# A change to a kernel

A Trainium2 kernel in Tile. Each change is traced through the code before it is run; then its result is given, and at the end why.

## The inputs

From the reference program:

~~~python
kernel_name = 'mk_cond_resid_d1_seqx_r4_d36b50'
def setup_inputs(seed: int=0):
    np.random.seed(seed)
    _w = jnp.asarray
    def _rec_inputs():
        import jax
        import jax.numpy as jnp
        _rk = jax.random.key(seed)
        x = -0.0005207 + 1.001 * jax.random.normal(jax.random.fold_in(_rk, 1), (8, 512, 256), jnp.float32)
        _lenS = 512 - jax.random.randint(jax.random.fold_in(_rk, 7), (8,), 0, max(1, 512 // 4) + 1, jnp.int32)
        _lenS2 = 512 - jax.random.randint(jax.random.fold_in(_rk, 8), (8,), 0, max(1, 512 // 4) + 1, jnp.int32)
        fside_Bx8_0 = jax.random.uniform(jax.random.fold_in(_rk, 11), (8, 8), jnp.float32, 0.0, 0.556406)
        condB_sharedgateprob = jax.random.uniform(jax.random.fold_in(_rk, 12), (8,), jnp.float32, 0.0, 0.794948)
        return (x, fside_Bx8_0, condB_sharedgateprob)
    x, fside_Bx8_0, condB_sharedgateprob = _rec_inputs()
    def _L0_cond_setup():
        import jax, jax.numpy as jnp
        import numpy as np
        E, B, S, D, F = (8, 2, 256, 256, 1024)
        key = jax.random.key(seed)
        ks = jax.random.split(key, 9)
        sc_d = 1.0 / np.sqrt(D)
        sc_f = 1.0 / np.sqrt(F)
        hidden_states = jax.random.normal(ks[0], (B, S, D), dtype=jnp.float32)
        gating_probs = jax.nn.softmax(jax.random.normal(ks[1], (B, E), dtype=jnp.float32), axis=-1)
        shared_gate_prob = jax.nn.sigmoid(jax.random.normal(ks[2], (B, 1), dtype=jnp.float32))
        Wg = jax.random.normal(ks[3], (E, D, F), dtype=jnp.float32) * sc_d
        Wu = jax.random.normal(ks[4], (E, D, F), dtype=jnp.float32) * sc_d
        Wd = jax.random.normal(ks[5], (E, F, D), dtype=jnp.float32) * sc_f
        Sg = jax.random.normal(ks[6], (D, F), dtype=jnp.float32) * sc_d
        Su = jax.random.normal(ks[7], (D, F), dtype=jnp.float32) * sc_d
        Sd = jax.random.normal(ks[8], (F, D), dtype=jnp.float32) * sc_f
        return {'hidden_states': hidden_states, 'gating_probs': gating_probs, 'shared_gate_prob': shared_gate_prob, 'Wg': Wg, 'Wu': Wu, 'Wd': Wd, 'Sg': Sg, 'Su': Su, 'Sd': Sd}
    _L0_cond_all = _L0_cond_setup()
    _L0_cond_in = {k: v for k, v in _L0_cond_all.items() if k in ('Wg', 'Wu', 'Wd', 'Sg', 'Su', 'Sd')}
    del _L0_cond_all
    return {'x': x, 'fside_Bx8_0': fside_Bx8_0, 'condB_sharedgateprob': condB_sharedgateprob, 'L0_cond_Wg': _L0_cond_in['Wg'], 'L0_cond_Wu': _L0_cond_in['Wu'], 'L0_cond_Wd': _L0_cond_in['Wd'], 'L0_cond_Sg': _L0_cond_in['Sg'], 'L0_cond_Su': _L0_cond_in['Su'], 'L0_cond_Sd': _L0_cond_in['Sd']}
~~~

## The kernel

This version passes the check below.

~~~python
from contextlib import ExitStack
import concourse.bass as bass
import concourse.tile as tile
from concourse import mybir
from concourse.bass import ts
from concourse.masks import make_identity
from concourse._compat import with_exitstack
F32 = mybir.dt.float32
AF = mybir.ActivationFunctionType
ALU = mybir.AluOpType
PSUM = bass.MemoryType.PSUM
@with_exitstack
def kernel_body(
    ctx: ExitStack,
    tc: tile.TileContext,
    x: bass.AP,
    gates: bass.AP,
    shared_gate: bass.AP,
    Wg: bass.AP,
    Wu: bass.AP,
    Wd: bass.AP,
    Sg: bass.AP,
    Su: bass.AP,
    Sd: bass.AP,
    out: bass.AP,
):
    nc = tc.nc
    B, S, D = x.shape
    E, _, F = Wg.shape
    P = 128
    HS = S // 2
    NT = S // P
    NE = E + 1
    NR = 4
    NH = B // NR
    C8 = (0.0, 0.5, -0.5, 1.0, -1.0, 2.0, -2.0, 4.0)
    CD = (0.0, 1.0, -1.0, 2.0)
    const = ctx.enter_context(tc.tile_pool(name="const", bufs=1))
    wpool = ctx.enter_context(tc.tile_pool(name="w", bufs=5))
    upool = ctx.enter_context(tc.tile_pool(name="u", bufs=4))
    fpool = ctx.enter_context(tc.tile_pool(name="wf", bufs=4))
    xpool = ctx.enter_context(tc.tile_pool(name="x4", bufs=4))
    vpool = ctx.enter_context(tc.tile_pool(name="v", bufs=3))
    pdpool = ctx.enter_context(tc.tile_pool(name="pd", bufs=4))
    hpool = ctx.enter_context(tc.tile_pool(name="h", bufs=5))
    sumpool = ctx.enter_context(tc.tile_pool(name="sum", bufs=9))
    tpool = ctx.enter_context(tc.tile_pool(name="t", bufs=1))
    apool = ctx.enter_context(tc.tile_pool(name="ap", bufs=1))
    vspool = ctx.enter_context(tc.tile_pool(name="vs", bufs=5))
    spool = ctx.enter_context(tc.tile_pool(name="s", bufs=3))
    dpool = ctx.enter_context(tc.tile_pool(name="d", bufs=5))
    udpool = ctx.enter_context(tc.tile_pool(name="ud", bufs=2))
    iopool = ctx.enter_context(tc.tile_pool(name="io", bufs=2))
    dram = ctx.enter_context(
        tc.tile_pool(name="dram", bufs=1, space=bass.MemoryType.DRAM)
    )
    ps_g = ctx.enter_context(tc.tile_pool(name="ps_g", bufs=3, space=PSUM))
    ps_o = ctx.enter_context(tc.tile_pool(name="ps_o", bufs=1, space=PSUM))
    ps_s = ctx.enter_context(tc.tile_pool(name="ps_s", bufs=1, space=PSUM))
    ident = const.tile([P, P], F32, name="ident")
    make_identity(nc, ident)
    gp = nc.gpsimd
    ve = nc.vector
    paced = [False]
    def behind_in_order(ins, name):
        tc.add_manual_dep(
            ins.ins, name,
            mybir.DependencyInfo(
                mybir.DependencyClass.NoSync, mybir.DependencyReason.DATA
            ),
        )
    def transfer(to, at):
        ins = nc.sync.dma_start(to, at)
        if paced[0]:
            traced = reversed(nc.cur_bb.bb.instructions)
            product = next(i for i in traced if i.engine == mybir.EngineType.PE)
            behind_in_order(ins, product.name)
    def mm(to, w, b, start):
        nc.tensor.matmul(to, w, b, start=start, stop=True, skip_group_check=True)
    def weights(e):
        return (Wg[e], Wu[e], Wd[e]) if e < E else (Sg, Su, Sd)
    coef = const.tile([P, NE, B], F32, name="coef")
    gt = const.tile([P, B, E], F32, name="gt")
    sgt = const.tile([P, B], F32, name="sgt")
    def load_gates():
        nc.scalar.dma_start(
            gt.rearrange("p b e -> p (b e)"),
            gates.rearrange("b e -> (b e)").partition_broadcast(P),
        )
        nc.scalar.dma_start(sgt, shared_gate.partition_broadcast(P))
    def make_coef():
        rest = const.tile([P, B], F32, name="rest")
        gp.tensor_scalar(rest, sgt, -1.0, 1.0, ALU.mult, ALU.add)
        for e in range(E):
            gp.tensor_tensor(coef[:, e, :], gt[:, :, e], rest, ALU.mult)
        gp.tensor_copy(coef[:, E, :], sgt)
    def new_po(name):
        return ps_o.tile([P, S], F32, tag="po", name=name)
    def new_stage(name):
        return ps_s.tile([P, S], F32, tag="st", name=name)
    def new_g(m, name):
        return ps_g.tile([P, S], F32, tag=f"g{m}", name=name)
    def touch_banks():
        banks = [
            pool.tile([P, S], F32, tag=tag, name=f"touch{tag}{k}")
            for pool, tag, n in (
                (ps_g, "g0", 3), (ps_g, "g1", 3), (ps_o, "po", 1), (ps_s, "st", 1)
            )
            for k in range(n)
        ]
        zero = spool.tile([P, 2 * S], mybir.dt.bfloat16, tag="sg", name="zero")[:, :S]
        ve.memset(zero, 0.0)
        warm = const.tile([P, 1], F32, name="warm")
        nc.scalar.activation(warm, ident[:, 0:1], AF.Silu)
        for bank in banks:
            nc.tensor.matmul(bank, zero[:, 0:P], zero, start=True, stop=True)
    hub_dram, form_dram = {}, {}
    hub = {}
    def dram_tile(name, shape):
        return dram.tile(shape, F32, tag=name, name=name)
    def first_rows(rows):
        for b in range(NR):
            pool = xpool if b < 2 else iopool
            xv = hub[b] = pool.tile(
                [P, 2, S], F32, tag="x4" if b < 2 else "io", name=f"xv{b}_0"
            )
            for k in (1, 0):
                pt = (new_po if k else new_stage)(f"ptx{b}_{k}")
                at = pt.rearrange("d (l t h) -> d t h l", l=4, h=32)
                for t in range(NT):
                    nc.tensor.transpose(at[:, t], rows[b][:, t, ts(k, P)], ident)
                if k == 1:
                    nc.scalar.copy(xv[:, 1], pt)
                    continue
                for s in range(2):
                    c = C8[2 * b + s]
                    if c == 0.0:
                        ve.tensor_copy(xv[:, 0, ts(s, HS)], pt[:, ts(s, HS)])
                    else:
                        ve.scalar_tensor_tensor(
                            xv[:, 0, ts(s, HS)], xv[:, 1, ts(s, HS)], -c,
                            pt[:, ts(s, HS)], ALU.mult, ALU.add,
                        )
            to = hub_dram[0, b] = dram_tile(f"xd0_{b}", [P, 2, S])
            transfer(to, xv)
            yield
    class Unit:
        pass
    units = []
    for h in range(NH):
        for e in range(NE):
            u = Unit()
            u.n, u.h, u.e = len(units), h, e
            u.opens, u.closes = e == 0, e == NE - 1
            u.name = f"{h}_{e}"
            u.WR, u.WD, u.Pt, u.Dt, u.rows, u.cols, u.HB, u.X = ({} for _ in range(8))
            u.UD, u.V, u.S = {}, {}, {}
            units.append(u)
    def half(t, s):
        return t[:, ts(s, HS)]
    def load_weights(u, b):
        t = u.WR[b] = wpool.tile([P, 2, 2, 2, P], F32, tag="w", name=f"w{u.name}_{b}")
        for m in range(2):
            transfer(
                t[:, m].rearrange("p k j f -> p k (j f)"),
                weights(u.e)[m][:, ts(b, 2 * P)].rearrange("(k p) f -> p k f", p=P),
            )
    def make_at(u, b):
        t = u.WR[b]
        first = 1 if C8[2 * b] == 0.0 else 0
        st = new_stage(f"at{u.name}_{b}").rearrange("p (m j f) -> p m j f", m=2, j=2)
        for j in range(first, 2):
            nc.scalar.mul(st[:, :, j], t[:, :, 0, j], C8[2 * b + j])
        ve.tensor_tensor(
            t[:, :, 1, first:], st[:, :, first:], t[:, :, 1, first:], ALU.add
        )
    def load_d(u, b):
        t = u.WD[b] = dpool.tile([P, 2, D], F32, tag="wd", name=f"wd{u.name}_{b}")
        transfer(
            t,
            weights(u.e)[2][2 * b * P : (2 * b + 2) * P].rearrange("(c p) d -> p c d", p=P),
        )
        if CD[b] != 0.0:
            ve.scalar_tensor_tensor(
                t[:, :, P:], t[:, :, :P], CD[b], t[:, :, P:], ALU.mult, ALU.add
            )
    def form_d(u, b, b2):
        made = u.UD[b, b2] = udpool.tile(
            [P, 2, 3, P], F32, tag="ud", name=f"ud{u.name}_{b}{b2}"
        )
        U = made[:, :, 0]
        gp.tensor_tensor(U, u.WD[b][:, :, P:], u.WD[b2][:, :, P:], ALU.subtract)
        d = CD[b] - CD[b2]
        if d != 1.0:
            gp.tensor_scalar(U, U, 1.0 / d, 0.0, ALU.mult, ALU.add)
        for r, row in enumerate((b, b2)):
            gp.tensor_tensor(made[:, :, 1 + r], U, u.WD[row][:, :, :P], ALU.subtract)
    accs = [{} for _ in range(NH)]
    def tile_of(h, key):
        accs[h][key] = apool.tile(
            [P, S], F32, tag=f"acc{key[0]}{key[1]}", name=f"acc{key[0]}{key[1]}_{h}"
        )
        return accs[h][key]
    def put(h, key, bank, s):
        acc = accs[h]
        if key not in acc:
            if s == 1.0:
                nc.scalar.copy(tile_of(h, key), bank)
            else:
                nc.scalar.mul(tile_of(h, key), bank, s)
        elif s == 1.0:
            ve.tensor_add(acc[key], bank, acc[key])
        elif s == -1.0:
            ve.tensor_sub(acc[key], acc[key], bank)
        else:
            ve.scalar_tensor_tensor(acc[key], bank, s, acc[key], ALU.mult, ALU.add)
    class Task:
        def __init__(self, u, kind, b, b2=None, k=None):
            self.u, self.kind, self.b, self.b2, self.k = u, kind, b, b2, k
            self.name = f"{kind}{b}{'' if b2 is None else b2}{'' if k is None else k}_{u.name}"
            self.bank, self.other = {}, {}
            if kind == "C":
                self.i, self.js = 2 * b + k, (2 * b2, 2 * b2 + 1)
                self.key = b, b2, k
            elif kind == "S":
                self.i, self.js = 2 * b, (2 * b + 1,)
                self.key = b, b, 0
            self.w = P * len(self.js) if kind != "H" else 0
        def load(self):
            u = self.u
            if self.kind == "H":
                if u.n:
                    t = self.xv = xpool.tile([P, 2, S], F32, tag="x4", name=f"xv{self.name}")
                    transfer(t, hub_dram[u.h, self.b])
                else:
                    self.xv = hub[self.b]
                return
            n = len(self.js)
            self.v = vpool.tile([P, n, HS], F32, tag="v", name=f"v{self.name}")
            self.vb = xpool.tile([P, 2, n, HS], F32, tag="x4", name=f"vb{self.name}")
            if (u.h, self.key) in form_dram:
                at = form_dram[u.h, self.key]
                transfer(self.v, at[:, 0])
                transfer(self.vb, at[:, 1:3])
                return
            xi, xj = hub[self.b], hub[self.js[0] // 2]
            si = self.i % 2
            vi, Bi = half(xi[:, 0], si), half(xi[:, 1], si)
            if n == 2:
                ve.tensor_tensor(
                    self.v, vi.unsqueeze(1).to_broadcast([P, 2, HS]),
                    xj[:, 0].rearrange("p (j s) -> p j s", j=2), ALU.subtract,
                )
            else:
                ve.tensor_tensor(self.v[:, 0], vi, half(xj[:, 0], 1), ALU.subtract)
            for q, j in enumerate(self.js):
                d = C8[self.i] - C8[j]
                ve.scalar_tensor_tensor(
                    self.vb[:, 0, q], half(xj[:, 1], j % 2), d, self.v[:, q],
                    ALU.mult, ALU.add,
                )
                ve.scalar_tensor_tensor(
                    self.vb[:, 1, q], Bi, -d, self.v[:, q], ALU.mult, ALU.subtract
                )
            at = form_dram[u.h, self.key] = dram_tile(
                f"xf{u.h}_{''.join(map(str, self.key))}", [P, 3, n, HS]
            )
            transfer(at[:, 0], self.v)
            transfer(at[:, 1:3], self.vb)
        def form_u(self):
            u, n = self.u, len(self.js)
            at_i = u.WR[self.b][:, :, 1, self.i % 2]
            t = self.U = upool.tile([P, 2, n, P], F32, tag="u", name=f"u{self.name}")
            st = new_stage(f"su{self.name}").rearrange("p (q m f) -> p m q f", m=2, q=2)
            for q, j in enumerate(self.js):
                d = C8[self.i] - C8[j]
                if d == 1.0:
                    nc.scalar.copy(st[:, :, q], at_i)
                else:
                    nc.scalar.mul(st[:, :, q], at_i, 1.0 / d)
            for q, j in enumerate(self.js):
                d = C8[self.i] - C8[j]
                at_j = u.WR[j // 2][:, :, 1, j % 2]
                ve.scalar_tensor_tensor(
                    t[:, :, q], at_j, -1.0 / d, st[:, :, q], ALU.mult, ALU.add
                )
        def form_w(self, r):
            u, n = self.u, len(self.js)
            if n == 1:
                if r == 0:
                    t = self.Ws = fpool.tile([P, 2, 2, P], F32, tag="wf", name=f"w{self.name}")
                    gp.tensor_tensor(
                        t, self.U.to_broadcast([P, 2, 2, P]),
                        u.WR[self.b][:, :, 0], ALU.subtract,
                    )
                    self.W = t[:, :, 0:1], t[:, :, 1:2]
                return
            if r == 0:
                self.W = []
            t = fpool.tile([P, 2, 2, P], F32, tag="wf", name=f"w{self.name}_{r}")
            a_i = u.WR[self.b][:, :, 0, self.i % 2].unsqueeze(2).to_broadcast([P, 2, 2, P])
            gp.tensor_tensor(
                t, self.U, a_i if r == 0 else u.WR[self.b2][:, :, 0], ALU.subtract
            )
            self.W.append(t)
        def seed(self, m):
            if self.kind == "H":
                return
            u = self.u
            if self.kind == "S":
                if m == 0:
                    return
                bank = self.bank[0] = new_g(1, f"b{self.name}")
                p = u.Pt[self.b]
                bank = bank.rearrange("p (m s) -> p m s", m=2)
                nc.scalar.copy(bank, p[:, :, HS:])
                ve.tensor_sub(bank, bank, p[:, :, :HS])
                return
            bank = self.bank[m] = new_g(m, f"b{self.name}_{m}")
            nc.scalar.copy(bank, u.Pt[self.b2][:, m])
            pi = u.Pt[self.b][:, m, ts(self.k, HS)]
            bank = bank.rearrange("p (j s) -> p j s", j=2)
            ve.tensor_sub(bank, bank, pi.unsqueeze(1).to_broadcast([P, 2, HS]))
        def stage1(self, m):
            u = self.u
            if self.kind == "H":
                t, xv = u.WR[self.b], self.xv
                bank = self.bank[m] = new_g(m, f"b{self.name}_{m}")
                for j in range(2):
                    mm(half(bank, j), t[:, m, 0, j], half(xv[:, 0], j), j == 0)
                if m == 0:
                    u.Pt[self.b] = pdpool.tile([P, 2, S], F32, tag="P", name=f"P{self.name}")
                    u.Dt[self.b] = pdpool.tile([P, 2, S], F32, tag="D", name=f"D{self.name}")
                nc.scalar.copy(u.Pt[self.b][:, m], bank)
            elif self.kind == "S":
                if m:
                    return
                bank = self.bank[0]
                for n in range(2):
                    mm(half(bank, n), self.U[:, n, 0], self.v[:, 0], False)
            else:
                bank = self.bank[m]
                for q in range(2):
                    mm(half(bank, q), self.U[:, m, q], self.v[:, q], False)
        def take(self, m):
            if self.kind == "C":
                other = self.other[m] = new_g(m, f"o{self.name}_{m}")
                ve.tensor_sub(other, self.u.Dt[self.b2][:, m], self.bank[m])
            elif self.kind == "S" and m:
                bank, other = self.bank[0], self.other[0]
                ve.tensor_sub(
                    other.rearrange("p (m s) -> p m s", m=2),
                    self.u.Dt[self.b][:, :, HS:],
                    bank.rearrange("p (m s) -> p m s", m=2),
                )
        def silu(self, bank):
            s = spool.tile([P, S], F32, tag="sg", name=f"sg{self.name}_{nc.next_id() if False else len(sgs)}")
            sgs.append(0)
            nc.scalar.activation(s, bank, AF.Silu)
            return s
        def feature(self, to, s, row, bank):
            b = NR * self.u.h + row
            ve.scalar_tensor_tensor(
                to, s, coef[:, self.u.e, b : b + 1], bank, ALU.mult, ALU.mult
            )
        def stage2(self, m, r):
            u, b, b2 = self.u, self.b, self.b2
            if self.kind == "H":
                if r:
                    return
                t, xv, bank = u.WR[b], self.xv, self.bank[m]
                for j in range(2):
                    mm(half(bank, j), t[:, m, 1, j], half(xv[:, 1], j), False)
                if m == 0:
                    self.sg = self.silu(bank)
                else:
                    R = u.rows[b] = sumpool.tile([P, 2, S], F32, tag="sum", name=f"r{b}_{u.name}")
                    diag = R.rearrange("p e (h s) -> p (e h) s", h=2)[:, 0:4:3]
                    self.feature(
                        diag, self.sg.rearrange("p (h s) -> p h s", h=2), b,
                        bank.rearrange("p (h s) -> p h s", h=2),
                    )
                nc.scalar.copy(u.Dt[b][:, m], bank)
            elif self.kind == "S":
                if m == 0:
                    return
                bank = self.other[0] if r == 0 else self.bank[0]
                for n in range(2):
                    mm(half(bank, n), self.W[r][:, n, 0], self.vb[:, r, 0], False)
                if r == 1:
                    as2 = bank.rearrange("p (m s) -> p m s", m=2)
                    ve.tensor_add(as2, as2, u.Dt[b][:, :, :HS])
                s = spool.tile([P, S], F32, tag="sg", name=f"sg{self.name}_{r}")[:, :HS]
                nc.scalar.activation(s, half(bank, 0), AF.Silu)
                R = u.rows[b]
                self.feature(half(R[:, r], 1 - r), s, b, half(bank, 1))
            else:
                bank = self.other[m] if r == 0 else self.bank[m]
                for q in range(2):
                    mm(half(bank, q), self.W[r][:, m, q], self.vb[:, r, q], False)
                if r == 1:
                    as2 = bank.rearrange("p (j s) -> p j s", j=2)
                    ve.tensor_add(
                        as2, as2,
                        u.Dt[b][:, m, ts(self.k, HS)].unsqueeze(1).to_broadcast([P, 2, HS]),
                    )
                if m == 0:
                    s = spool.tile([P, S], F32, tag="sg", name=f"sg{self.name}_{r}")
                    nc.scalar.activation(s, bank, AF.Silu)
                    self.other["s", r] = s
                    return
                s = self.other["s", r]
                for key in ((b, b2), (b2, b)):
                    if key not in u.HB:
                        u.HB[key] = hpool.tile(
                            [P, 2, S], F32, tag="h", name=f"h{key[0]}{key[1]}_{u.name}"
                        )
                if r == 0:
                    self.feature(u.HB[b, b2][:, self.k], s, b2, bank)
                else:
                    self.feature(
                        u.HB[b2, b][:, :, ts(self.k, HS)],
                        s.rearrange("p (j s) -> p j s", j=2), b,
                        bank.rearrange("p (j s) -> p j s", j=2),
                    )
        def finish(self):
            u, b, b2 = self.u, self.b, self.b2
            if self.kind != "C" or self.k == 0:
                return
            t = u.X[b, b2] = tpool.tile([P, 2, S], F32, tag="t", name=f"X{b}{b2}_{u.name}")
            for q in range(2):
                st = new_stage(f"sx{b}{b2}{q}_{u.name}")
                nc.scalar.copy(st, u.HB[b2, b][:, q])
                ve.tensor_sub(t[:, q], st, u.HB[b, b2][:, q])
            for what in (("c", b2, (b, b2)), ("c", b, (b2, b)), ("r", b, (b, b2)), ("r", b2, (b2, b))):
                sums.append((u, *what))
    sgs = []
    sums = []
    def add_sum():
        u, which, n, at = sums.pop(0)
        if which == "r":
            gp.tensor_tensor(u.rows[n], u.rows[n], u.HB[at], ALU.add)
            return
        first = n not in u.cols
        if first:
            u.cols[n] = sumpool.tile([P, 2, S], F32, tag="sum", name=f"c{n}_{u.name}")
        gp.tensor_tensor(
            u.cols[n], u.rows[n] if first else u.cols[n], u.HB[at], ALU.add
        )
    def flush_sums(u, n):
        while any(w is u and k == n for w, _, k, _ in sums):
            add_sum()
    kept = {}
    def keep(u, key):
        kept[u.h, key] = dram_tile(f"kept{u.h}{key[0]}{key[1]}", [P, S])
        transfer(kept[u.h, key], accs[u.h][key])
    def carried_dram(u, name, b, b2):
        key = u.h, (name, b, b2)
        if key not in kept:
            kept[key] = dram_tile(f"k{u.h}{name}{b}{b2}", [P, S])
        return kept[key]
    def load_carried(u, name, b, b2):
        t = u.V[name, b, b2] = vspool.tile(
            [P, S], F32, tag="vs", name=f"{name}{b}{b2}_{u.name}"
        )
        if not u.opens:
            transfer(t, carried_dram(u, name, b, b2))
    late = []
    def close_late():
        while late:
            V, b, b2 = late.pop(0)
            acc = accs[-1]
            gp.tensor_tensor(acc["b", b2], acc["b", b2], V, ALU.subtract)
            gp.tensor_tensor(acc["b", b], acc["b", b], V, ALU.add)
    def last(u):
        return u.closes and u.h + 1 == NH
    def pair(u, b, b2):
        d = CD[b] - CD[b2]
        bank = {}
        def fill(name):
            bank[name] = new_po(f"{name}{b}{b2}_{u.name}")
            if not u.opens:
                nc.scalar.copy(bank[name], u.V[name, b, b2])
        def products(name, form, at):
            o, t = bank[name], u.V[name, b, b2]
            for n in range(2):
                mm(o, u.UD[b, b2][:, n, form], at()[:, n], u.opens and n == 0)
            if not last(u):
                nc.scalar.copy(t, o)
                transfer(carried_dram(u, name, b, b2), t)
            elif name == "R":
                put(u.h, ("B", b2), o, d)
                nc.scalar.copy(t, o)
            elif name == "S":
                put(u.h, ("B", b), o, -d)
                ve.tensor_sub(u.V["R", b, b2], u.V["R", b, b2], o)
            else:
                ve.tensor_add(u.V["R", b, b2], o, u.V["R", b, b2])
                late.append((u.V["R", b, b2], b, b2))
        groups = (
            ("R", 1, lambda: u.HB[b, b2]), ("S", 2, lambda: u.HB[b2, b]),
            ("T", 0, lambda: u.X[b, b2]),
        )
        return [
            (lambda n=n: fill(n), lambda n=n, f=f, at=at: products(n, f, at))
            for n, f, at in groups
        ]
    def row_sums(u, b):
        key, acc, bank = ("b", b), accs[u.h], {}
        def fill():
            close_late()
            flush_sums(u, b)
            bank["p"] = new_po(f"p{b}_{u.name}")
            bank["full"] = key in acc
            if bank["full"]:
                nc.scalar.copy(bank["p"], acc[key])
        def first():
            po, full = bank["p"], bank["full"]
            for n in range(2):
                mm(po, u.WD[b][:, n, :P], u.rows[b][:, n], not full and n == 0)
            nc.scalar.copy(acc[key] if full else tile_of(u.h, key), po)
            if u.closes and not last(u):
                keep(u, key)
        def second():
            po, full = bank["q"], bank["fullB"]
            for n in range(2):
                mm(po, u.WD[b][:, n, P:], u.cols[b][:, n], not full and n == 0)
            key = "B", b
            nc.scalar.copy(acc[key] if full else tile_of(u.h, key), po)
            if u.closes and not last(u):
                keep(u, ("B", b))
        def fill_q():
            key = "B", b
            bank["q"] = new_po(f"q{b}_{u.name}")
            bank["fullB"] = key in acc
            if key in acc:
                nc.scalar.copy(bank["q"], acc[key])
        return [(fill, first), (fill_q, second)]
    def squares(a, b, q):
        return a[b].rearrange("s (k q d) -> q s k d", k=2, d=32)[q]
    def load_turned(to, b):
        at = x[b].rearrange("(c r t) d -> r t c d", r=32, t=NT)
        for k in (1, 0):
            for q in range(4):
                yield transfer(
                    to[:, k].rearrange("p (t c d) -> p t c d", t=NT, d=32)[ts(q, 32)],
                    at[:, :, :, ts(4 * k + q, 32)],
                )
    def io_tile(name):
        return iopool.tile([P, 2, S], F32, tag="io", name=name)
    def prepare(h):
        for b in range(NR):
            to = hub_dram[h, b] = dram_tile(f"xd{h}_{b}", [P, 2, S])
            rows, both = io_tile(f"xin{b}_{h}"), io_tile(f"xt{b}_{h}")
            yield from load_turned(rows, NR * h + b)
            yield
            yield
            for k in (1, 0):
                ve.transpose(both[:, k], rows[:, k])
                yield
            for s in range(2):
                c = C8[2 * b + s]
                if c != 0.0:
                    ve.scalar_tensor_tensor(
                        both[:, 0, ts(s, HS)], both[:, 1, ts(s, HS)], -c,
                        both[:, 0, ts(s, HS)], ALU.mult, ALU.add,
                    )
                yield
            transfer(to, both)
            yield
        for b in range(NR):
            t = io_tile(f"sf{b}_{h}")
            transfer(t, hub_dram[h, b])
            yield
            yield
            d = C8[2 * b] - C8[2 * b + 1]
            v = t[:, 0, 0:HS]
            gp.tensor_tensor(v, v, t[:, 0, HS:], ALU.subtract)
            nc.scalar.mul(t[:, 1, HS:], t[:, 1, HS:], d)
            nc.scalar.mul(t[:, 1, :HS], t[:, 1, :HS], -d)
            yield
            gp.tensor_tensor(t[:, 1, HS:], t[:, 1, HS:], v, ALU.add)
            gp.tensor_tensor(t[:, 1, :HS], t[:, 1, :HS], v, ALU.subtract)
            yield
            to = form_dram[h, (b, b, 0)] = dram_tile(f"xf{h}_{b}{b}0", [P, 3, 1, HS])
            for n, at in enumerate((v, t[:, 1, HS:], t[:, 1, :HS])):
                transfer(to[:, n, 0], at)
            yield
        for b, b2 in PAIRS:
            for k in range(2):
                i, js = 2 * b + k, (2 * b2, 2 * b2 + 1)
                ti, tj = io_tile(f"fi{b}{b2}{k}_{h}"), io_tile(f"fj{b}{b2}{k}_{h}")
                transfer(tj, hub_dram[h, b2])
                for n in range(2):
                    transfer(
                        ti[:, :, ts(n, HS)], hub_dram[h, b][:, :, ts(k, HS)]
                    )
                yield
                yield
                v = ti[:, 0]
                gp.tensor_tensor(v, v, tj[:, 0], ALU.subtract)
                for q, j in enumerate(js):
                    d = C8[i] - C8[j]
                    nc.scalar.mul(half(tj[:, 1], q), half(tj[:, 1], q), d)
                    nc.scalar.mul(half(ti[:, 1], q), half(ti[:, 1], q), -d)
                yield
                gp.tensor_tensor(tj[:, 1], tj[:, 1], v, ALU.add)
                yield
                gp.tensor_tensor(ti[:, 1], ti[:, 1], v, ALU.subtract)
                yield
                to = form_dram[h, (b, b2, k)] = dram_tile(f"xf{h}_{b}{b2}{k}", [P, 3, 2, HS])
                for n, at in enumerate((v, tj[:, 1], ti[:, 1])):
                    transfer(to[:, n], at.rearrange("p (j s) -> p j s", j=2))
                yield
    def close_rows(h):
        for i in range(NR):
            y = io_tile(f"y{i}_{h}")
            for r in range(2):
                transfer(y[:, r], kept[h, ("bB"[r], i)])
            yield
            for b, b2 in PAIRS:
                if i not in (b, b2):
                    continue
                s, d = 1.0 if i == b else -1.0, CD[b] - CD[b2]
                vs = io_tile(f"vs{i}_{b}{b2}_{h}")
                transfer(vs[:, 0], kept[h, ("T", b, b2)])
                transfer(vs[:, 1], kept[h, ("S", b, b2)])
                yield
                yield
                ve.tensor_sub(vs[:, 0], vs[:, 0], vs[:, 1])
                yield
                if i == b:
                    ve.scalar_tensor_tensor(
                        y[:, 1], vs[:, 1], -d, y[:, 1], ALU.mult, ALU.add
                    )
                    yield
                transfer(vs[:, 1], kept[h, ("R", b, b2)])
                yield
                yield
                ve.tensor_add(vs[:, 0], vs[:, 0], vs[:, 1])
                yield
                if i == b2:
                    ve.scalar_tensor_tensor(
                        y[:, 1], vs[:, 1], d, y[:, 1], ALU.mult, ALU.add
                    )
                    yield
                ve.scalar_tensor_tensor(y[:, 0], vs[:, 0], s, y[:, 0], ALU.mult, ALU.add)
                yield
            if CD[i] != 0.0:
                ve.scalar_tensor_tensor(
                    y[:, 1], y[:, 0], -CD[i], y[:, 1], ALU.mult, ALU.add
                )
                yield
            t = io_tile(f"to{i}_{h}")
            for r in range(2):
                ve.transpose(t[:, r], y[:, r])
                yield
            xr = y.rearrange("p a (c d) -> p (a c) d", d=32).rearrange(
                "p (c k) d -> p c k d", k=2
            )
            for q in range(4):
                transfer(xr[ts(q, 32)], squares(x, NR * h + i, q))
                yield
            yield
            for r in range(2):
                gp.tensor_tensor(
                    xr[:, :, r], t[:, r].rearrange("p (c d) -> p c d", d=32), xr[:, :, r],
                    ALU.add,
                )
                yield
            for q in range(4):
                transfer(squares(out, NR * h + i, q), xr[ts(q, 32)])
                yield
    def load_back(b):
        t = hpool.tile([P, NT, D], F32, tag="h", name=f"back{b}")
        transfer(t, x[NR * (NH - 1) + b].rearrange("(p t) d -> p t d", t=NT))
        return t
    def turn_back(b, back):
        acc = accs[-1]
        if CD[b] != 0.0:
            put(NH - 1, ("B", b), acc["b", b], -CD[b])
        for c in range(2):
            bank = new_g(c, f"row{b}_{c}")
            rows = bank.rearrange("p (t d) -> p t d", t=2)
            for n, (t, r) in enumerate(((0, 0), (1, 0), (0, 1), (1, 1))):
                nc.tensor.matmul(
                    rows[:, t, ts(r, P)], acc["bB"[r], b][:, ts(2 * c + t, P)], ident,
                    start=n == 0, stop=True, is_transpose=True, skip_group_check=True,
                )
            ve.tensor_add(back[:, 2 * c : 2 * c + 2], rows, back[:, 2 * c : 2 * c + 2])
            at = out[NR * (NH - 1) + b].rearrange("(p t) d -> p t d", t=NT)
            transfer(at[:, 2 * c : 2 * c + 2], back[:, 2 * c : 2 * c + 2])
        yield
    PAIRS = ((0, 1), (0, 2), (1, 2), (0, 3), (1, 3), (2, 3))
    def unit_tasks(u, nxt):
        for what in "01a H2 01b S2 02a 02b 12a H3 12b S3 03a 03b +H0 13a +S0 13b +H1 23a +S1 23b".split():
            at = u
            if what[0] == "+":
                at, what = nxt, what[1:]
                if at is None:
                    continue
            if what[0] in "HS":
                yield Task(at, what[0], int(what[1]))
            else:
                yield Task(at, "C", int(what[0]), int(what[1]), "ab".index(what[2]))
    tasks = [Task(units[0], k, b) for k, b in (("H", 0), ("H", 1), ("S", 0), ("S", 1))]
    for u in units:
        nxt = units[u.n + 1] if u.n + 1 < len(units) else None
        tasks += unit_tasks(u, nxt)
    place = {t.name: n for n, t in enumerate(tasks)}
    LOAD, FORM = 2, 2
    before, form_at = {}, {}
    def at_step(n, what):
        before.setdefault(max(n, 0), []).append(what)
    for n, t in enumerate(tasks):
        u = t.u
        if t.kind == "H":
            at_step(n - 6, lambda u=u, t=t: load_weights(u, t.b))
            at_step(n - 3, lambda u=u, t=t: make_at(u, t.b))
        at_step(n - LOAD, t.load)
        if t.kind != "H":
            form_at.setdefault(max(n - FORM, 0), []).append(t.form_u)
            at_step(n, lambda t=t: t.form_w(0))
            at_step(n, lambda t=t: t.form_w(1))
    DOWN = {
        4: "01", 5: "01", 6: "01", 8: "02", 9: "02 02", 10: "12", 11: "12", 12: "12",
        13: "03", 14: "03", 15: "03", 16: "r0 r0", 17: "13", 18: "13 13", 19: "r1", 20: "r1 23",
        21: "23 23", 23: "r2 r2", 27: "r3 r3",
    }
    FORM_D = {(0, 1): 2, (0, 2): 6, (1, 2): 8, (0, 3): 11, (1, 3): 15, (2, 3): 18}
    LOAD_D = (-5, -3, 1, 4)
    down_at = {}
    for u in units:
        base = place[f"C010_{u.name}"]
        streams = {}
        for what in ("r0", "r1", "r2", "r3", "01", "02", "12", "03", "13", "23"):
            streams[what] = (
                row_sums(u, int(what[1])) if what[0] == "r"
                else pair(u, int(what[0]), int(what[1]))
            )
        for n, groups in DOWN.items():
            for w in groups.split():
                down_at.setdefault(base + n, []).append(streams[w].pop(0))
                if w[0] != "r":
                    name = "TSR"[len(streams[w])]
                    at_step(
                        base + n - 2,
                        lambda u=u, name=name, w=w: load_carried(u, name, int(w[0]), int(w[1])),
                    )
        for (b, b2), n in FORM_D.items():
            at_step(base + n, lambda u=u, b=b, b2=b2: form_d(u, b, b2))
        for b, n in enumerate(LOAD_D):
            at_step(base + n, lambda u=u, b=b: load_d(u, b))
    HAND = {mybir.EngineType.PE, mybir.EngineType.Pool}
    by_hand = ExitStack()
    by_hand.enter_context(tc.manual_schedule(engines=HAND))
    touch_banks()
    load_gates()
    rows = []
    for b in range(NR):
        t = hpool.tile([P, NT, D], F32, tag="h", name=f"xin{b}")
        transfer(t, x[b].rearrange("(p t) d -> p t d", t=NT))
        rows.append(t)
    for _ in first_rows(rows):
        pass
    make_coef()
    aside = [prepare(1), close_rows(0)]
    for n in range(max(max(down_at), len(tasks)) + 1):
        nxt = tasks[n] if n < len(tasks) else None
        cur = tasks[n - 1] if 0 < n <= len(tasks) else None
        u = (cur or nxt or tasks[-1]).u
        for what in before.pop(n, ()):
            what()
        if n == 4:
            paced[0] = True
        ahead = tasks[n + 1] if n + 1 < len(tasks) else None
        for fill, _ in down_at.get(n, ()):
            if fill:
                fill()
        for m in range(2):
            if nxt:
                nxt.stage1(m)
            if cur:
                cur.stage2(m, 0)
            for _, g in down_at.get(n, ())[m : m + 1]:
                g()
            if m and nxt and nxt.kind == "S":
                nxt.other[0] = new_g(1, f"o{nxt.name}")
            if m and ahead:
                ahead.seed(1)
            if cur:
                cur.stage2(m, 1)
            if nxt:
                nxt.take(m)
            if ahead and m == 0:
                ahead.seed(0)
            if m == 0:
                for form in form_at.pop(n, ()):
                    form()
            if sums:
                add_sum()
            if u.n >= 1:
                side = aside[0] if u.h == 0 else aside[1] if u.n > NE else None
                if side is not None:
                    next(side, None)
        if cur:
            cur.finish()
        if u.closes and u.h + 1 < NH and cur and cur.name.startswith("C23"):
            for _ in aside[0]:
                pass
    for _ in aside[1]:
        pass
    close_late()
    backs = [load_back(b) for b in range(NR)]
    for b in range(NR):
        for _ in turn_back(b, backs[b]):
            pass
    by_hand.close()
_INS = [
    "x",
    "fside_Bx8_0",
    "condB_sharedgateprob",
    "L0_cond_Wg",
    "L0_cond_Wu",
    "L0_cond_Wd",
    "L0_cond_Sg",
    "L0_cond_Su",
    "L0_cond_Sd",
]
_OUTS = [((8, 512, 256), "float32")]
def kernel(**inputs):
    import numpy as _np
    import concourse.bacc as _bacc
    import concourse.tile as _tile
    from concourse import mybir as _mybir
    from concourse.bass_utils import run_bass_kernel_spmd as _run
    nc = _bacc.Bacc("TRN2", target_bir_lowering=False, num_devices=1)
    arrays, args = {}, []
    for name in _INS:
        a = _np.ascontiguousarray(inputs[name])
        arrays[f"in_{name}_dram"] = a
        args.append(nc.dram_tensor(f"in_{name}_dram", a.shape, _mybir.dt.from_np(a.dtype), kind="ExternalInput").ap())
    for i, (shape, dtype) in enumerate(_OUTS):
        dt = _mybir.dt.from_np(_np.dtype(dtype))
        args.append(nc.dram_tensor(f"out_{i}_dram", shape, dt, kind="ExternalOutput").ap())
    with _tile.TileContext(nc) as tc:
        kernel_body(tc, *args)
    r = _run(nc, [arrays], core_ids=[0])
    got = tuple(r.results[0][f"out_{i}_dram"] for i in range(len(_OUTS)))
    return got[0]
~~~

## The check

Each version is built for the chip and then run in the instruction-level simulator with its race detector on. The run must end, and the outputs must be finite and agree with the reference within bounds. A version can fail by a data race, a semaphore race, a deadlock, NaN or inf, wrong values, a read of memory that it has not written, or a refusal by the build. The simulator fills memory that was never written with NaN and refuses most reads of bytes that still belong to an earlier tile. Tile gives a tile its slot at its first write; tiles of one tag take their slots in the order in which the code first writes them, while other ready work may be reordered; a deadlock over slots is found when the kernel is built. The race detector takes semaphore waits and drains, with what follows from them, as order. Queue order serves between TensorE's matmuls and transposes, except in the row-tile case below; on another engine it does not order a compute instruction's write after an earlier compute instruction's read, whatever the distance. It also counts as data races, when nothing orders them, two engines on one PSUM bank and 32-partition quadrant, reads included; two matmuls from different row tiles of one tiling mode into one bank and quadrant; and two Pool instructions in which different Q7 cores both read or both write the same 16 partitions, the cores being counted from each operand's start partition. A wait on an engine's compute instruction covers its earlier compute instructions. Most reads of SBUF or PSUM bytes last written under another tensor's name are refused, padding included.

## Change 1, to the kernel above

~~~diff
--- before.py
+++ after.py
@@ -723,12 +723,12 @@
             at_step(n, lambda t=t: t.form_w(0))
             at_step(n, lambda t=t: t.form_w(1))
     DOWN = {
-        4: "01", 5: "01", 6: "01", 8: "02", 9: "02 02", 10: "12", 11: "12", 12: "12",
-        13: "03", 14: "03", 15: "03", 16: "r0 r0", 17: "13", 18: "13 13", 19: "r1", 20: "r1 23",
-        21: "23 23", 23: "r2 r2", 27: "r3 r3",
+        4: "01", 5: "01", 6: "01", 8: "02", 9: "02", 10: "02 12", 11: "12", 12: "12",
+        13: "03 03", 14: "03", 15: "r0 r0", 17: "13 13", 18: "13", 19: "r1", 20: "r1",
+        21: "23", 22: "23 23", 23: "r2", 24: "r2", 27: "r3", 28: "r3",
     }
     FORM_D = {(0, 1): 2, (0, 2): 6, (1, 2): 8, (0, 3): 11, (1, 3): 15, (2, 3): 18}
-    LOAD_D = (-5, -3, 1, 4)
+    LOAD_D = (-5, -2, 2, 6)
     down_at = {}
     for u in units:
         base = place[f"C010_{u.name}"]
@@ -780,9 +780,17 @@
         for m in range(2):
             if nxt:
                 nxt.stage1(m)
+            groups = down_at.get(n, ())
+            if m == 0 and len(groups) > 2:
+                raise ValueError(groups)
+            groups = [g for _, g in groups[m : m + 1]]
+            if cur and cur.kind == "S" and m:
+                for g in groups:
+                    g()
+                groups = []
             if cur:
                 cur.stage2(m, 0)
-            for _, g in down_at.get(n, ())[m : m + 1]:
+            for g in groups:
                 g()
             if m and nxt and nxt.kind == "S":
                 nxt.other[0] = new_g(1, f"o{nxt.name}")
~~~

### Trace

1. The hunks.
- `DOWN`: moves the down-projection groups between steps. It touches the single PSUM slot `po` (`ps_o`, bufs=1), the `vs` tiles through `load_carried` at `base + n - 2`, and the times at which `u.UD`, `u.HB`, `u.X`, `u.rows`, `u.cols` and `u.WD` are read.
- `LOAD_D`: the `wd` loads for b = 1, 2, 3 move from offsets -3, 1, 4 to -2, 2, 6 (`dpool`, bufs=5).
- Main loop: adds a guard on `len(groups) > 2`. When `cur` is an S task and m = 1, the group's products are traced before `cur.stage2(1, 0)`.

2. Time axis. With `base` at C010, the offsets of the tasks are: 0 01a, 1 H2, 2 01b, 3 S2, 4 02a, 5 02b, 6 12a, 7 H3, 8 12b, 9 S3, 10 03a, 11 03b, 12 +H0, 13 13a, 14 +S0, 15 13b, 16 +H1, 17 23a, 18 +S1, 19 23b. The period is 20. A task at offset p runs `stage2` and `finish` in step p+1. The last unit has no + tasks and finishes earlier.

3. Group counts. Each pair appears three times: 01 at 4, 5, 6; 02 at 8, 9, 10; 12 at 10, 11, 12; 03 at 13, 13, 14; 13 at 17, 17, 18; 23 at 21, 22, 22. Each row appears twice: r0 at 15, 15; r1 at 19, 20; r2 at 23, 24; r3 at 27, 28. Every stream is emptied.

4. Can the guard fire? Offsets 20 and above fold onto the next unit's 0 to 8. Folded: 0 r1; 1 23; 2 23 23; 3 r2; 4 r2 (previous unit) then 01; 7 r3; 8 r3 (previous) then 02. No step holds more than two groups, so `ValueError` is not raised.

5. Are operands traced before their groups read them? `X[0,1]` comes from `finish` at step 3, and T01 is at 6. `X[0,2]` is made at 6, `X[1,2]` at 9, `X[0,3]` at 12, `X[1,3]` at 16, `X[2,3]` at 20. The T groups are at 10, 12, 14, 18, 22, and the R groups at 8, 10, 13, 17, 21 also follow the second half-task. `form_d` at 2, 6, 8, 11, 15, 18 needs `WD[1]` (loaded at -2), `WD[2]` (at 2, needed at 6) and `WD[3]` (at 6, needed at 11). All lookups resolve. r0's `flush_sums(u, 0)` at 15 follows the last pair with row 0, queued at step 12; r1 at 19 follows step 16; r2 at 23 follows step 20.

6. The single slot of tag `t` (`tpool`, bufs=1) holds `X`. Each `X` is released only after its T products on TensorE.
- `X[0,1]`: written end of 3, read at 6 (m=0); the next write is at the end of 6. In order.
- `X[1,2]`: written end of 9, read at 12; next write end of 12. In order.
- `X[0,3]`: end of 12, read at 14. `X[1,3]`: end of 16, read at 18. `X[2,3]`: end of 20, read at 22; the next unit's `X[0,1]` comes at 23. In order.
- `X[0,2]`: written end of step 6, now read by T02 in step 10. `X[1,2]` is traced at the end of step 9 by `ve.tensor_sub(t[:, q], st, u.HB[b, b2][:, q])`. Previously "02 02" at 9 placed T02 at m=1 of step 9, before that `finish`. The write now precedes the previous tile's last read in trace order.

7. Does that inversion form a cycle? `tc.manual_schedule(engines=HAND)` covers PE and Pool; the body of that call is not printed, and its name together with `HAND` indicates those two engines keep trace order. VectorE and ScalarE are free to reorder ready work. The write of `X[1,2]` must wait for T02's matmuls. In step 10, m=0, TensorE runs `nxt.stage1(0)` of 03a, then `cur.stage2(0, 0)` of S3, which returns at m == 0, then T02. So only work up to 03a's `stage1(0)` lies before T02 on TensorE.
- 03a's bank comes from `seed(0)` in step 9, traced before `finish`. Its `U` comes from `form_u` at step 8. `t.load` for 03a is at step 8. None depends on the `X[1,2]` write.
- T02's `fill` takes `po` after S02 (step 9) and copies `u.V["T",0,2]`, loaded at 8. It is independent of `X[1,2]`.
- The stalled `finish` holds the stage bank `st` (`sx120`, `ps_s`, bufs=1) from `nc.scalar.copy(st, u.HB[b2, b][:, q])` until the subtraction. The next `st` tiles are `sx121`, then `make_at` for +H0, at step 12 - 3 = 9 in `before`, which precedes `finish`; then `form_u` in step 10, traced after the m=0 group. No `st` user sits ahead of T02 on TensorE's dependency path.
- Pool: `form_w` of 03a in `before` at step 10 feeds `stage2` at 11, after T02.
So T02 can run and free the slot, provided VectorE places T02's prerequisites ahead of the stalled write. Tile assigns the slot at first write and reorders other ready work, and the prerequisites are earlier in trace or on ScalarE. No cycle follows from this tag alone.

8. Tag `po` at step 10. Both fills are traced first: T02, then R12. R12's fill waits for T02's release through `nc.scalar.copy(t, o)`, traced later on ScalarE. ScalarE is not pinned, so the copy can go first. For opening units there is no fill copy and the matmuls write `po` in group order. At folded step 4 with an opening next unit, r2's q fill is written by copy, or by matmul at m=0, before R01's matmul at m=1, so the tag order holds. The moved products at S steps (4 and 10, m=1) need only the m=0 group's release.

9. Tag `h` (bufs=5), two tiles per pair. HB01 and HB10 are written at 1; HB02 pair at 5; HB12 pair at step 7, m=1, as tiles five and six, needing HB01, freed by R01 at 4 and the sums. At step 11 the 03 pair needs HB10 and HB02 (R02 at 8): free. At step 14, m=1, the 13 pair needs slots with HB03 (R at 13) and HB30 (S at 13) and the 12 pair (10, 11) read. At 18 the 23 pair finds 13's R and S groups done at 17. The next unit's 01 pair at 21 has HB23, HB32 live plus two: four.

10. Tag `ud` (bufs=2). `form_d` 12 at step 8 needs UD01 (T at 6). `form_d` 03 at 11 needs UD02 (T02 at 10). 13 at 15 needs UD12 (12); 23 at 18 needs UD03 (14); next 01 at 22 needs UD13 (18); next 02 at 26 needs UD23 (22). All closed.

11. Tag `wd` (bufs=5). `WD[0]` dies at 15, `WD[1]` at 20, `WD[2]` at 24, `WD[3]` at 28. Next loads come at 15, 18, 22, 26. At 15 five are live; 18 reuses `WD[0]`; 22 reuses `WD[1]`; 26 reuses `WD[2]`. Each is free in time.

12. Tag `sum` (bufs=9). Next rows: 0 at 13, 1 at 17, 2 at 22, 3 at 28 (m=1); next cols 1 and 0 from 24. With all eight live, r0' is ninth; r1' follows r0's two releases at 15. At 22 live are rows 2, 3, cols 2, 3, r0', r1', r2': seven. No overflow.

13. Tag `vs` (bufs=5). Loads at 8 (T02, R12), 9, 10, 11, 11, 12: at 11 live are S12, T12, R03, S03, at 12 T03 after S12: at most five. In the last unit R02, R12 and R03 stay in `late` until `close_late` at 15 and hold three slots; R01 leaves at folded 7. S03 is written at... `load_carried` transfers into it at 11, T12 at 10, R03 at 11. In first-write order: R02, R12 held; S12 (9), T12 (10) make four; R03 takes the fifth slot; S03 takes S12's after step 11; T03 takes T12's after 12. TensorE order permits this chain, but the `transfer` calls are paced behind earlier matmuls only, so no cycle arises unless the DMA queue is blocked in order, and that queue is not pinned.

14. `put` in the last unit. R01 at 4 adds into `acc["B",1]`, whose previous-unit copy was at folded 0. R02 at 8 adds into `("B", 2)` after folded 4. R03 at 13 follows folded 8. `late` updates on `acc["b", 3]` at 15 follow folded 7. At folded 8 the q group of r3 precedes R02 on a different key. After r3's fill at 27, `close_late` has applied R23. Values are consistent. `close_rows(0)` starts at unit 10 and reads `kept` from unit 8, complete by offset 8 of unit 9.

15. Weighing. No value or unwritten-read fault was found. The riskiest new access is the `X[1,2]` write traced before T02's read of `X[0,2]` on the one-slot tag `t`, with the tight `vs` chain second. It is closed by T02 standing at m=0 of step 10, before `form_at.pop(n, ())` takes the next `st` tile. A build-time slot deadlock remains possible; a pass is forecast.

Verdict before the run: it passes the check (chance of passing: 62 in 100).

### Result

The version deadlocked.

~~~text
DeadlockException: Deadlock detected!
Tile q2_0_0_1667 (needed by I-1672, InstMatmult from kernel.py::79) is waiting for a slot of tag 'po' of pool 'ps_o' (bufs=1); all of that tag's slots are held by R01_0_1_1668.
Tile bC021_0_1_1_1701 (needed by I-1702, InstTensorCopy from kernel.py::320) is waiting for a slot of tag 'g1' of pool 'ps_g' (bufs=3); all of that tag's slots are held by bC020_0_1_1_1637, bS2_0_1_1593, oS2_0_1_1636.
Tile wC021_0_1_1_1720 (needed by I-1721, InstTensorTensor from kernel.py::302) is waiting for a slot of tag 'wf' of pool 'wf' (bufs=4); all of that tag's slots are held by wC020_0_1_0_1653, wC020_0_1_1_1655, wC021_0_1_0_1718, wS2_0_1_1600.
If the tiles on a line above must be live at the same time, raise bufs= for their tag or give some of them another tag.
  line 854, in kernel: with _tile.TileContext(nc) as tc:
~~~

## Trying a fix

`q2_0_0` waits for the one `po` slot, held by `R01_0_1`. `24: "r2"` of unit 0_0 folds onto step 4 of unit 0_1, giving the groups [q2, R01]. All fills come before `for m in range(2):`. `fill_q` of an opening unit copies nothing, so q2 is first written by its matmul at m=0; R01's fill copies at once and takes `po`. R01 frees it only after its m=1 matmul, which TensorE keeps behind q2's. The `g1` and `wf` lines follow: S2's `stage2` stands behind both groups. The change split "r2 r2" over 23 and 24, and "r3 r3" likewise, so `28: "r3"` meets R02 at step 8; unit 1_0 repeats both. In these four places the second group's fill should follow the first group's products. Tracing fills per m cures all four places and keeps the new `DOWN`.

~~~diff
--- before.py
+++ after.py
@@ -775,8 +775,7 @@
             paced[0] = True
         ahead = tasks[n + 1] if n + 1 < len(tasks) else None
-        for fill, _ in down_at.get(n, ()):
-            if fill:
+        for m in range(2):
+            for fill, _ in down_at.get(n, ())[m : m + 1]:
                 fill()
-        for m in range(2):
             if nxt:
                 nxt.stage1(m)
~~~

q2's matmul and its copy out are now traced before R01's fill, so `po` passes in TensorE's order; q3 and R02 do the same. Group 0 still fills before `stage1(0)`, and no second group is a row's first fill, so sums and `close_late` keep their places. Remaining risks are the early `X12` write on tag `t` and the last unit's five `vs` slots; recounting finds an order for both, so a pass is more likely. Chance of passing: 77 in 100.

The patched version passed the check.

The run confirms that the new fill order removes the deadlock with the new `DOWN`, `LOAD_D` and S-step order kept; the patched version was not run on a chip. It cures the fault and adds no wait of its own. It gives up the early place in the trace of each second group's fill, which had stood before the m=0 work. No run tested the folded step 8, unit 1_0 or the `g1` and `wf` reading alone.

## Why change 1 failed

Tile gives a slot at a tile's first write, in code order within a tag; that is the check's rule. On a one-slot tag that order must agree with the order in which TensorE, kept in trace order by `manual_schedule`, releases the tiles. Before the change each double step, "r1 23" included, held groups of one unit, so both were seeded by a copy or neither was, and no uncopied first group preceded a copied second. The build finds the cycle.

On a chip. The build stops while the instructions are being ordered, so no program exists and nothing reaches a chip.

The trace in hindsight. Step 8 visited the place and closed it on one case: "At folded step 4 with an opening next unit". The failing combination is the reverse: the previous unit opens and the next does not. `if key in acc:` in `fill_q` is then false, while `if not u.opens:` in `fill` is true. Step 4 had already listed the fold. Step 14 looked at folded 8 only for the accumulator keys, not for the slot. Step 15 ranked tag `t` as the main risk; the patched version keeps that `DOWN`, so step 7's inversion and step 13's `vs` chain built there. Step 8's "(4 and 10, m=1)" also leaves out step 15, where `cur` is +S0 and r0's second group is moved. Step 6's "In order" for `X[2,3]` does not hold in the last unit: without + tasks its 23b is at offset 15, so `X[2,3]` is traced at the end of step 16, before T13 at 18. The first kernel has that inversion too, and neither slip is the fault. Steps 7 and 15 also put a `form_u` with its `st` tile in step 10. `form_at` holds one there only in the last unit; in every other unit the task at offset 12 is +H0, which forms no `U`, and the next `form_u` is that of 13a in step 11. It still comes after T02, so this is not the fault either.

To carry over. When a schedule change puts two users of a one-slot PSUM tag into one step, find each tile's first write for every branch of its conditional seeding, including across a unit boundary. Check that the first-write order matches the order of their matmuls on a TensorE held in trace order.
